# A change to a kernel

A Trainium2 kernel in Tile for eight cores. Each change is traced through the code before it is run; then its result is given, and at the end why.

## The inputs

From the reference program:

~~~python
kernel_name = 'mk_conv_attn_hybrid_d2_conv_nchw128_c48a10'
~~~

The reference program's inputs, by name, type and shape, before any split over the cores:

~~~text
x: bfloat16 [4, 128, 64, 64]
L0_conv_norm_w: bfloat16 [128]
L0_conv_norm_b: bfloat16 [128]
L0_conv_Wq: bfloat16 [128, 128]
L0_conv_bq: bfloat16 [128]
L0_conv_Wk: bfloat16 [128, 128]
L0_conv_bk: bfloat16 [128]
L0_conv_Wv: bfloat16 [128, 128]
L0_conv_bv: bfloat16 [128]
L0_conv_Wo: bfloat16 [128, 128]
L0_conv_bo: bfloat16 [128]
L1_attn_W_kv: bfloat16 [2048, 128]
L1_attn_q_proj: bfloat16 [8, 128]
L1_ffn_router_w: bfloat16 [128, 8]
L1_ffn_router_b: bfloat16 [8]
L1_ffn_expert_w: bfloat16 [8, 128, 128]
L1_ffn_expert_b: bfloat16 [8, 128]
~~~

## The kernel

This version passes the check below. Lines that stand in the diff are not repeated here, as marked.

~~~python
import ml_dtypes
import numpy as np
import concourse.bass as bass
from concourse import mybir
ACT = mybir.ActivationFunctionType
OP = mybir.AluOpType
AX = mybir.AxisListType
BF = mybir.dt.bfloat16
F32 = mybir.dt.float32
U32 = mybir.dt.uint32
GROUPS = [list(range(8))]
C = 128
UNITS = [512, 512, 512, 256, 256]
BIG = 1.0e30
def input_shard_spec():
    return {"x": (("core_a", "core_b"), None, None, None)}
def sparse_row(h):
    return 32 * (h // 2) + h % 2
def const_tables():
    ident = np.eye(128, dtype=np.float32)
    gmat = np.kron(np.eye(32, dtype=np.float32), np.full((4, 4), 0.25, np.float32))
    hm = np.zeros((128, 2), np.float32)
    for h in range(8):
        hm[sparse_row(h), h % 2] = 1.0
    iota = np.tile(np.arange(8, dtype=np.float32), (128, 1))
    f = np.concatenate([ident, gmat, iota], axis=1)
    up = np.triu(np.ones((128, 128), np.float32))
    sel = np.zeros((128, 8, 128), np.float32)
    for e in range(8):
        sel[e, e, :] = 1.0
    b = np.concatenate([ident, up, 8.0 * up, np.full((128, 128), 8.0, np.float32), sel.reshape(128, 1024), hm], axis=1)
    pm = np.zeros((8, 128, 4, 8), np.float32)
    for p in range(8):
        for r in range(8):
            same = r // 2 == p // 2
            cur = same and p % 2 == 1 and r % 2 == 0
            pm[p, :, 0, r] = 1.0 if same else 0.0
            pm[p, :, 1, r] = 1.0 if cur else 0.0
            pm[p, :, 2, r] = 0.0 if same else -BIG
            pm[p, :, 3, r] = 0.0 if cur else -BIG
    return f, b.astype(ml_dtypes.bfloat16), pm.reshape(8 * 128, 32)
def kernel(tc, ins, outs):
    nc = tc.nc
    out = outs[0].rearrange("b c h w -> c b (h w)")
    x = ins["x"].rearrange("b c h w -> c (b h w)")
    pid = nc.sync.partition_id()
    NU = len(UNITS)
    starts = [sum(UNITS[:i]) for i in range(NU)]
    ftab, btab, ptab = const_tables()
    ftab_d = nc.inline_tensor(ftab, name="ftab")
    btab_d = nc.inline_tensor(btab, name="btab")
    ptab_d = nc.inline_tensor(ptab, name="ptab")
    with (
        tc.tile_pool(name="const", bufs=1) as cp,
        tc.tile_pool(name="work", bufs=2) as wp,
        tc.tile_pool(name="psum", bufs=1, space=bass.MemoryType.PSUM) as pp,
# ... lines 57 to 67 stand in the diff
            nc.sync.dma_start(xk[:, i * 512:(i + 1) * 512], x[:, i * 512:(i + 1) * 512])
        wq, wk, wv, wo = [cp.tile([128, 128], BF, name=n) for n in ("wq", "wk", "wv", "wo")]
        for t, n in ((wq, "Wq"), (wk, "Wk"), (wv, "Wv"), (wo, "Wo")):
            nc.scalar.dma_start(t[:], ins["L0_conv_" + n][:, :])
        ft = cp.tile([128, 264], F32, name="ft")
        bt = cp.tile([128, 4 * 128 + 1024 + 2], BF, name="bt")
        nc.scalar.dma_start(bt[:], btab_d[:, :])
        nc.scalar.dma_start(ft[:], ftab_d[:, :])
        for i in range(NU):
            q0, n = starts[i], UNITS[i]
            nc.sync.dma_start(xq[:, q0:q0 + n], x[:, bass.ds((pid % 2) * n + 2 * q0, n)])
        pm = cp.tile([128, 4, 8], F32, name="pm")
        nc.sync.dma_start(pm[:].rearrange("p a b -> p (a b)"), ptab_d[bass.ds(pid * 128, 128), :])
        idf, gmat, iota = ft[:, 0:128], ft[:, 128:256], ft[:, 256:264]
        idb, triu, tri8, ones8 = (bt[:, 128 * i:128 * i + 128] for i in range(4))
        sel = bt[:, 512:1536].rearrange("p (e f) -> p e f", e=8)
        hmask = bt[:, 1536:1538]
        vecs_b = cp.tile([128, 8], BF, name="vecs_b")
        cols = ("norm_w", "norm_b", "bq", "bv")
        for i, n in enumerate(cols):
            nc.scalar.dma_start(vecs_b[:, i:i + 1], ins["L0_conv_" + n].rearrange("(p o) -> p o", o=1))
        bo_r = cp.tile([1, 128], BF, name="bo_r")
        nc.scalar.dma_start(bo_r[:], ins["L0_conv_bo"].rearrange("(o p) -> o p", o=1))
        wkv = cp.tile([128, 8, 2, 128], BF, name="wkv")
        nc.scalar.dma_start(wkv[:], ins["L1_attn_W_kv"].rearrange("(h d k) c -> d h k c", h=8, k=2))
        qp = cp.tile([8, 128], BF, name="qp")
        nc.scalar.dma_start(qp[:], ins["L1_attn_q_proj"][:, :])
        rw_b = cp.tile([128, 8], BF, name="rw_b")
        nc.scalar.dma_start(rw_b[:], ins["L1_ffn_router_w"][:, :])
        rb_b = cp.tile([128, 8], BF, name="rb_b")
        nc.scalar.dma_start(rb_b[:], ins["L1_ffn_router_b"].rearrange("(o e) -> o e", o=1).broadcast_to([128, 8]))
        ew = cp.tile([128, 8, 128], BF, name="ew")
        nc.scalar.dma_start(ew[:], ins["L1_ffn_expert_w"].rearrange("e d c -> d e c"))
        eb = cp.tile([8, 128], BF, name="eb")
        nc.scalar.dma_start(eb[:], ins["L1_ffn_expert_b"][:, :])
        nhalf = cp.tile([128, 4], F32, name="nhalf")
        nc.vector.memset(nhalf[:], -0.5)
        ones1 = cp.tile([1, 128], BF, name="ones1")
        nc.vector.memset(ones1[:], 1.0)
        vecs = cp.tile([128, 8], F32, name="vecs")
        nc.vector.tensor_copy(vecs[:, 0:4], vecs_b[:, 0:4])
        nw, nb_ = vecs[:, 0:1], vecs[:, 1:2]
        st = cp.tile([128, 8, 6], F32, name="st")
        for i in range(8):
            nc.vector.bn_stats(st[:, i, :], xk[:, i * 512:(i + 1) * 512])
        mv = cp.tile([128, 2], F32, name="mv")
        nc.vector.bn_aggr(mv[:], st[:].rearrange("p a b -> p (a b)"))
        m2 = cp.tile([128, 2], F32, name="m2")
        nc.vector.tensor_copy(m2[:, 0:1], mv[:, 0:1])
        nc.vector.scalar_tensor_tensor(out=m2[:, 1:2], in0=mv[:, 0:1], scalar=mv[:, 0:1], in1=mv[:, 1:2], op0=OP.mult, op1=OP.add)
        gps = ps_w()
        nc.tensor.matmul(gps[:, 0:2], lhsT=gmat, rhs=m2[:], start=True, stop=True)
        gs = cp.tile([128, 8], F32, name="gs")
        nc.vector.tensor_copy(gs[:, 0:2], gps[:, 0:2])
        nc.vector.tensor_tensor(out=gs[:, 2:3], in0=gs[:, 0:1], in1=gs[:, 0:1], op=OP.mult)
        nc.vector.scalar_tensor_tensor(out=gs[:, 3:4], in0=gs[:, 1:2], scalar=1e-5, in1=gs[:, 2:3], op0=OP.add, op1=OP.subtract)
        nc.gpsimd.tensor_tensor(out=gs[:, 4:5], in0=gs[:, 3:4], in1=nhalf[:, 0:1], op=OP.pow)
        av = cp.tile([128, 4], F32, name="av")
        nc.vector.tensor_tensor(out=av[:, 0:1], in0=gs[:, 4:5], in1=nw, op=OP.mult)
        nc.vector.tensor_tensor(out=av[:, 1:2], in0=gs[:, 0:1], in1=av[:, 0:1], op=OP.mult)
        nc.vector.tensor_tensor(out=av[:, 2:3], in0=nb_, in1=av[:, 1:2], op=OP.subtract)
        a_c, b_c = av[:, 0:1], av[:, 2:3]
        wT = cp.tile([128, 3, 128], BF, name="wT")
        tp = ps_w(BF)
        for i, w in enumerate((wq, wk, wv)):
            nc.tensor.transpose(tp[:, i * 128:(i + 1) * 128], w[:], idb)
        nc.scalar.copy(wT[:].rearrange("p a b -> p (a b)"), tp[:, 0:384])
        SC = 128.0 ** -0.5
        mp = ps_w()
        nc.tensor.matmul(mp[:, 0:128], lhsT=wT[:, 0, :], rhs=wT[:, 1, :], start=True, stop=True)
        nc.tensor.matmul(mp[:, 128:256], lhsT=wT[:, 2, :], rhs=wo[:], start=True, stop=True)
        msb = cp.tile([128, 128], F32, name="msb")
        wvo = cp.tile([128, 128], F32, name="wvo")
        nc.scalar.copy(msb[:], mp[:, 0:128])
        nc.scalar.copy(wvo[:], mp[:, 128:256])
        ga = cp.tile([128, 128], BF, name="ga")
        va = cp.tile([128, 128], BF, name="va")
        nc.vector.tensor_scalar(out=ga[:], in0=msb[:], scalar1=a_c, scalar2=SC, op0=OP.mult, op1=OP.mult)
        nc.vector.tensor_scalar(out=va[:], in0=wvo[:], scalar1=a_c, scalar2=None, op0=OP.mult)
        bb = cp.tile([128, 128], F32, name="bb")
        nc.vector.tensor_copy(bb[:], b_c.broadcast_to([128, 128]))
        bvb = cp.tile([128, 128], BF, name="bvb")
        nc.vector.tensor_copy(bvb[:], vecs_b[:, 3:4].broadcast_to([128, 128]))
        cps = ps_w()
        nc.tensor.matmul(cps[:, 0:128], lhsT=bb[:], rhs=wvo[:], start=True, stop=False)
        nc.tensor.matmul(cps[:, 0:128], lhsT=bvb[:], rhs=wo[:], start=False, stop=False)
        nc.tensor.matmul(cps[:, 0:128], lhsT=ones1[:], rhs=bo_r[:], start=False, stop=True)
        nc.tensor.matmul(cps[:, 128:129], lhsT=msb[:], rhs=b_c, start=True, stop=False)
        nc.tensor.matmul(cps[:, 128:129], lhsT=wT[:, 1, :], rhs=vecs_b[:, 2:3], start=False, stop=True)
        crow = cp.tile([128, 128], F32, name="crow")
        nc.vector.tensor_copy(crow[:], cps[:, 0:128])
        qb = cp.tile([128, 1], F32, name="qb")
        nc.vector.tensor_scalar(out=qb[:], in0=cps[:, 128:129], scalar1=a_c, scalar2=SC, op0=OP.mult, op1=OP.mult)
        qt = cp.tile([128, 2048], BF, name="qt")
        def make_q(i):
            p = ps_w()
            nc.tensor.matmul(p[:], lhsT=ga[:], rhs=xq[:, i * 512:(i + 1) * 512], start=True, stop=True)
            nc.scalar.activation(qt[:, i * 512:(i + 1) * 512], p[:], ACT.Identity, scale=a_c, bias=qb[:])
        va_all = cp.tile([128, 32, 130], BF, name="va_all")
        nc.gpsimd.memset(va_all[:, :, 128:129], 1.0)
        def make_v(g):
            p = ps_w()
            for k in range(4):
                nc.tensor.matmul(p[:, k * 128:(k + 1) * 128], lhsT=xk[:, (4 * g + k) * 128:(4 * g + k + 1) * 128], rhs=va[:], start=True, stop=True)
            nc.vector.tensor_tensor(
                out=va_all[:, 4 * g:4 * g + 4, 0:128], in0=p[:].rearrange("p (a b) -> p a b", a=4),
                in1=crow[:].unsqueeze(1).broadcast_to([128, 4, 128]), op=OP.add,
            )
        make_q(0)
        for g in range(8):
            make_v(g)
        xqT = cp.tile([128, 16, 128], BF, name="xqT")
        def make_xt(i):
            p = ps_w(BF)
            for k in range(4):
                nc.tensor.transpose(p[:, k * 128:(k + 1) * 128], xq[:, (4 * i + k) * 128:(4 * i + k + 1) * 128], idb)
            nc.vector.tensor_copy(xqT[:, 4 * i:4 * i + 4, :].rearrange("p a b -> p (a b)"), p[:])
        wkT = cp.tile([128, 8, 128], BF, name="wkT")
        wvT = cp.tile([128, 8, 128], BF, name="wvT")
        qsel = cp.tile([128, 8, 32], BF, name="qsel")
        rwf = cp.tile([128, 8], F32, name="rwf")
        rbf = cp.tile([128, 8], F32, name="rbf")
        def make_w2():
            for kv, dst in ((0, wkT), (1, wvT)):
                for g in range(2):
# ... lines 193 to 198 stand in the diff
            nc.vector.memset(qsel[:], 0.0)
            for i in range(2):
                nc.vector.tensor_scalar(
                    out=qsel[:].rearrange("p (j i) m -> p j i m", i=2)[:, :, i, i],
                    in0=p[:, 0:8].rearrange("p (j i) -> p j i", i=2)[:, :, i], scalar1=1.0, scalar2=None, op0=OP.mult,
# ... lines 204 to 209 stand in the diff
            nc.gpsimd.memset(t[:], 0.0)
        ebase = cp.tile([128, 4], F32, name="ebase")
        nc.vector.memset(ebase[:], float(np.e))
        mrun = cp.tile([128, 1], F32, name="mrun0")
# ... lines 214 to 251 stand in the diff
                nc.vector.bn_stats(s6[:, c, :], t[:, c, :])
            for c in range(nch):
                nc.vector.bn_aggr(mvt[:, c, :], s6[:, c, :])
            ve = wp.tile([128, 4], F32, name="ve" + tag)
# ... lines 256 to 261 stand in the diff
                )
        def bcast_all(dst, src):
            with tc.collective(replica_groups=GROUPS, shared_outs=[dst], sems=1) as cc:
                (rv,) = cc.sems
                cc.remote_dma_broadcast_einops(dst, src, remote_sem=rv, repeat="R p f -> S p R f")
                cc.wait_inc(rv, 16, acquire=[dst])
        def chain(i):
            nonlocal mrun, wrun
# ... lines 270 to 300 stand in the diff
            nc.vector.tensor_reduce(out=mx[:], in_=mm[:], axis=AX.X, op=OP.max)
            mprev = wp.tile([128, 1], F32, name="mprev")
            nc.vector.tensor_tensor(out=mprev[:], in0=mx[:, 1:2], in1=mrun[:], op=OP.max)
# ... lines 304 to 331 stand in the diff
                nc.tensor.matmul(pu[:, c * 8:(c + 1) * 8], lhsT=tri8, rhs=eTf[:, c, :], start=c == 0, stop=True)
            for c2 in range(nch):
                nc.tensor.matmul(pu[:, 32:40], lhsT=ones8, rhs=eTf[:, c2, :], start=c2 == 0, stop=c2 == nch - 1)
            for c in range(nch):
                for h in range(8):
                    nc.tensor.matmul(pu[:, 64 + c * 8 + h:65 + c * 8 + h], lhsT=vs[:, c, h * 128:(h + 1) * 128], rhs=eTf[:, c, h:h + 1], start=True, stop=True)
            us = wp.tile([128, 96], F32, name="us")
            blk = wp.tile([128, 16], F32, name="blk")
            nc.vector.tensor_copy(us[:, 64:64 + 8 * nch], pu[:, 64:64 + 8 * nch])
            nc.vector.tensor_reduce(out=blk[:, 0:8], in_=us[:, 64:64 + 8 * nch].rearrange("p (c h) -> p h c", c=nch), axis=AX.X, op=OP.add)
            nc.vector.tensor_copy(blk[:, 8:16], pu[:, 32:40])
# ... lines 343 to 348 stand in the diff
                tmp = wp.tile([128, 8, 16], F32, name="wtmp", tag="wtmp")
                nc.vector.tensor_tensor(out=tmp[:], in0=ball[:], in1=pm[:, row, :].unsqueeze(2).broadcast_to([128, 8, 16]), op=OP.mult)
                ts = wp.tile([128, 16], F32, name="wts", tag="wts")
                nc.vector.tensor_reduce(out=ts[:], in_=tmp[:].rearrange("p r f -> p f r"), axis=AX.X, op=OP.add)
                nc.vector.tensor_tensor(out=dst[:], in0=ts[:], in1=wrun[:], op=OP.add)
            wrun = wnew
            uf = wp.tile([128, 4, 8], F32, name="uf")
            nc.vector.tensor_tensor(out=uf[:, 0:nch], in0=us[:, 0:8 * nch].rearrange("p (c h) -> p c h", c=nch), in1=wprev[:, 8:16].unsqueeze(1).broadcast_to([128, nch, 8]), op=OP.add)
            rf = wp.tile([128, 4, 8], F32, name="rf")
# ... lines 358 to 364 stand in the diff
            nc.vector.tensor_copy(rsum[:, 0:n], pr[:, 0:n])
# ... lines 366 to 387 stand in the diff
                            pa[:, k * 256:(k + 1) * 256].rearrange("p (i t) -> p i t", i=2), lhsT=e[32 * j:32 * j + 32, c * 128:(c + 1) * 128],
# ... lines 389 to 420 stand in the diff
            nc.vector.tensor_tensor(out=lg[:, 0:nch], in0=pl[:, 0:8 * nch].rearrange("p (c e) -> p c e", c=nch), in1=rbf[:].unsqueeze(1).broadcast_to([128, nch, 8]), op=OP.add)
            mx = wp.tile([128, 4, 8], F32, name="mx8")
            ix = wp.tile([128, 4, 8], U32, name="ix8")
            for c in range(nch):
                nc.vector.max(out=mx[:, c, :], in_=lg[:, c, :])
                nc.vector.max_index(out=ix[:, c, :], in_max=mx[:, c, :], in_values=lg[:, c, :])
            d = wp.tile([128, 4], F32, name="d12")
# ... lines 428 to 433 stand in the diff
            sd = wp.tile([128, 4], F32, name="sd")
            nc.vector.tensor_scalar(out=sd[:, 0:nch], in0=ed[:, 0:nch], scalar1=1.0, scalar2=None, op0=OP.add)
            nc.vector.reciprocal(out=g[:, 0:nch, 0], in_=sd[:, 0:nch])
            nc.vector.tensor_tensor(out=g[:, 0:nch, 1], in0=g[:, 0:nch, 0], in1=ed[:, 0:nch], op=OP.mult)
            oh = wp.tile([128, 2, 4, 8], F32, name="oh")
            for k in range(2):
                nc.vector.tensor_tensor(out=oh[:, k, 0:nch], in0=iota.unsqueeze(1).broadcast_to([128, nch, 8]), in1=ixf[:, 0:nch, k:k + 1].broadcast_to([128, nch, 8]), op=OP.is_equal)
# ... lines 441 to 458 stand in the diff
                nc.vector.tensor_tensor(
# ... lines 460 to 504 stand in the diff
~~~

## The check

Each version is built for the chip and then run in the instruction-level simulator with its race detector on. The run must end, and the outputs must be finite and agree with the reference within bounds. A version can fail by a data race, a semaphore race, a deadlock, NaN or inf, wrong values, a read of memory that it has not written, or a refusal by the build. The simulator fills memory that was never written with NaN and refuses most reads of bytes that still belong to an earlier tile. Tile gives a tile its slot at its first write; tiles of one tag take their slots in the order in which the code first writes them, while other ready work may be reordered; a deadlock over slots is found when the kernel is built.

## Change 1, to the kernel above

~~~diff
--- before.py
+++ after.py
@@ -57,11 +57,13 @@
     ):
         tail = [False, 0]
         def ps_w(dt=F32):
+            return pp.tile([128, 512], dt, name="w", tag="w", bufs=1)
+        def ps_v(dt=F32):
             if tail[0]:
                 tail[1] += 1
-                if tail[1] % 2:
-                    return pp.tile([128, 512], dt, name="s", tag="s", bufs=3)
-            return pp.tile([128, 512], dt, name="w", tag="w", bufs=3)
+                if tail[1] % 3:
+                    return pp.tile([128, 512], dt, name="s", tag="s", bufs=2)
+            return pp.tile([128, 512], dt, name="v", tag="v", bufs=1)
         xk = cp.tile([128, 4096], BF, name="xk")
         xq = cp.tile([128, 2048], BF, name="xq")
         for i in range(8):
@@ -193,6 +195,7 @@
                     p = ps_w(BF)
                     for k in range(4):
                         nc.tensor.transpose(p[:, k * 128:(k + 1) * 128], wkv[:, 4 * g + k, kv, :], idb)
+                    yield
                     nc.vector.tensor_copy(dst[:, 4 * g:4 * g + 4, :].rearrange("p a b -> p (a b)"), p[:])
             p = ps_w(BF)
             nc.tensor.transpose(p[:, 0:8], qp[:], idb[0:8, 0:8])
@@ -204,6 +207,11 @@
                 )
             nc.vector.tensor_copy(rwf[:], rw_b[:])
             nc.vector.tensor_copy(rbf[:], rb_b[:])
+            for k in range(1, 4):
+                yield
+                make_q(k)
+                yield
+                make_xt(k)
         r0s = [cp.tile([128, 4, 4, 32], BF, name="r0_%d" % k) for k in range(2)]
         w0s = [cp.tile([128, 4, 4, 32], BF, name="w0_%d" % k) for k in range(2)]
         for t in r0s + w0s:
@@ -214,38 +222,7 @@
         nc.vector.memset(mrun[:], -BIG)
         wrun = cp.tile([128, 16], F32, name="wrun0")
         nc.vector.memset(wrun[:], 0.0)
-        t1s = {}
-        def stage1(i):
-            q0, n = starts[i], UNITS[i]
-            nk, nch = 512 // n, n // 128
-            o = pp.tile([128, 2, 2, 256], F32, name="o", tag="o", bufs=1)
-            q = qt[:, q0:q0 + n]
-            for g in range(32 // nk):
-                s = pp.tile([128, 512], F32, name="s", tag="s", bufs=3)
-                for k in range(nk):
-                    kt = g * nk + k
-                    nc.tensor.matmul(s[:, k * n:(k + 1) * n], lhsT=xk[:, kt * 128:(kt + 1) * 128], rhs=q, start=True, stop=True)
-                p = wp.tile([128, 512], BF, name="p", tag="p", bufs=14)
-                nc.scalar.activation(p[:], s[:], ACT.Exp)
-                for k in range(nk):
-                    kt = g * nk + k
-                    for c in range(nch):
-                        nc.tensor.matmul(
-                            o[:, c // 2, c % 2, 0:129], lhsT=p[:, k * n + c * 128:k * n + (c + 1) * 128], rhs=va_all[:, kt, 0:129],
-                            start=kt == 0 and c % 2 == 0, stop=kt == 31, skip_group_check=True,
-                        )
-                yield g
-            nh = (nch + 1) // 2
-            rinv = wp.tile([128, 4], F32, name="rinv")
-            nc.vector.reciprocal(out=rinv[:, 0:nch].rearrange("p (a b) -> p a b", a=nh), in_=o[:, 0:nh, :, 128])
-            t1 = wp.tile([128, 4, 128], F32, name="t1", bufs=3)
-            for c in range(nch):
-                nc.vector.scalar_tensor_tensor(
-                    out=t1[:, c, :], in0=o[:, c // 2, c % 2, 0:128], scalar=rinv[:, c:c + 1], in1=xqT[:, q0 // 128 + c, :],
-                    op0=OP.mult, op1=OP.add,
-                )
-            t1s[i] = t1
-        def layer_norm(t, z, tag, nch):
+        def ln_stats(t, tag, nch):
             s6 = wp.tile([128, 4, 6], F32, name="s6" + tag)
             mvt = wp.tile([128, 4, 2], F32, name="mv" + tag)
             for c in range(nch):
@@ -256,6 +233,8 @@
             nc.vector.tensor_scalar(out=ve[:, 0:nch], in0=mvt[:, 0:nch, 1], scalar1=1e-5, scalar2=None, op0=OP.add)
             rs = wp.tile([128, 4], F32, name="rs" + tag)
             nc.gpsimd.tensor_tensor(out=rs[:, 0:nch], in0=ve[:, 0:nch], in1=nhalf[:, 0:nch], op=OP.pow)
+            return mvt, rs
+        def ln_apply(t, z, mvt, rs, nch):
             for c in range(nch):
                 nc.vector.tensor_scalar(
                     out=z[:, c, :], in0=t[:, c, :], scalar1=mvt[:, c, 0:1], scalar2=rs[:, c:c + 1], op0=OP.subtract, op1=OP.mult,
@@ -270,31 +249,68 @@
             q0, n = starts[i], UNITS[i]
             nch = n // 128
             hp = 512 // n
-            t1 = t1s[i]
+            o = os_.pop(i)
+            nh = (nch + 1) // 2
+            rinv = wp.tile([128, 4], F32, name="rinv")
+            nc.vector.reciprocal(out=rinv[:, 0:nch].rearrange("p (a b) -> p a b", a=nh), in_=o[:, 0:nh, :, 128])
+            t1 = wp.tile([128, 4, 128], F32, name="t1", bufs=3)
+            for c in range(nch):
+                nc.vector.scalar_tensor_tensor(
+                    out=t1[:, c, :], in0=o[:, c // 2, c % 2, 0:128], scalar=rinv[:, c:c + 1], in1=xqT[:, q0 // 128 + c, :],
+                    op0=OP.mult, op1=OP.add,
+                )
+            mv1, rs1 = ln_stats(t1, "a", nch)
+            yield
+            yield
             z = wp.tile([128, 4, 128], BF, name="z1")
-            layer_norm(t1, z, "a", nch)
+            ln_apply(t1, z, mv1, rs1, nch)
+            yield
             pz = ps_w(BF)
             for c in range(nch):
                 nc.tensor.transpose(pz[:, c * 128:(c + 1) * 128], z[:, c, :], idb)
             zT = wp.tile([128, 512], BF, name="zT")
             nc.vector.tensor_copy(zT[:, 0:n], pz[:, 0:n])
-            yield "ln1"
+            yield
             ks = wp.tile([128, 8, n], BF, name="ks", tag="ks", bufs=2)
-            for h in range(0, 8, hp):
-                pk = ps_w()
-                for k in range(hp):
-                    nc.tensor.matmul(pk[:, k * n:(k + 1) * n], lhsT=wkT[:, h + k, :], rhs=zT[:, 0:n], start=True, stop=True)
-                nc.scalar.activation(ks[:, h:h + hp, :].rearrange("p a b -> p (a b)"), pk[:], ACT.Silu)
-            sp = ps_w()
-            for ii in range(2):
-                for j in range(4):
-                    nc.tensor.matmul(sp[32 * j:32 * j + 32, 0:n], lhsT=qsel[:, 2 * j + ii, :], rhs=ks[:, 2 * j + ii, :], start=ii == 0, stop=ii == 1, tile_position=(0, 32 * j))
-            mloc = wp.tile([128, 1], F32, name="mloc")
-            nc.vector.tensor_reduce(out=mloc[:], in_=sp[:, 0:n], axis=AX.X, op=OP.max)
+            vs = wp.tile([128, nch, 1024], BF, name="vs", tag="vs", bufs=2)
+            work = [("k", h) for h in range(0, 8, hp)] + [("v", q) for q in range(2 * nch)]
+            nk = 8 // hp
             ssb = wp.tile([128, 512], F32, name="ssb")
-            nc.vector.tensor_copy(ssb[:, 0:n], sp[:, 0:n])
-            mall = wp.tile([128, 8, 1], F32, name="mall")
-            bcast_all(mall[:], mloc[:])
+            mcum = wp.tile([128, 512], F32, name="mcum")
+            df = wp.tile([128, 512], F32, name="df")
+            def front(item):
+                kind, idx = item
+                p = ps_w()
+                if kind == "k":
+                    for k in range(hp):
+                        nc.tensor.matmul(p[:, k * n:(k + 1) * n], lhsT=wkT[:, idx + k, :], rhs=zT[:, 0:n], start=True, stop=True)
+                else:
+                    c, g = idx // 2, idx % 2
+                    nc.tensor.matmul(p[:], lhsT=zT[:, c * 128:(c + 1) * 128], rhs=wvT[:, 4 * g:4 * g + 4, :].rearrange("p a b -> p (a b)"), start=True, stop=True)
+                return p
+            def back(item, p):
+                kind, idx = item
+                if kind == "k":
+                    nc.scalar.activation(ks[:, idx:idx + hp, :].rearrange("p a b -> p (a b)"), p[:], ACT.Silu)
+                else:
+                    c, g = idx // 2, idx % 2
+                    nc.scalar.activation(vs[:, c, g * 512:(g + 1) * 512], p[:], ACT.Silu)
+            p = front(work[0])
+            for k, item in enumerate(work):
+                pn = front(work[k + 1]) if k + 1 < len(work) else None
+                back(item, p)
+                p = pn
+                if k == nk + 1:
+                    sp = ps_v()
+                    for ii in range(2):
+                        for j in range(4):
+                            nc.tensor.matmul(sp[32 * j:32 * j + 32, 0:n], lhsT=qsel[:, 2 * j + ii, :], rhs=ks[:, 2 * j + ii, :], start=ii == 0, stop=ii == 1, tile_position=(0, 32 * j))
+                    mloc = wp.tile([128, 1], F32, name="mloc")
+                    nc.vector.tensor_reduce(out=mloc[:], in_=sp[:, 0:n], axis=AX.X, op=OP.max)
+                    mall = wp.tile([128, 8, 1], F32, name="mall")
+                    bcast_all(mall[:], mloc[:])
+                    nc.vector.tensor_copy(ssb[:, 0:n], sp[:, 0:n])
+                yield "silu" if k + 1 < len(work) else "silu_end"
             mm = wp.tile([128, 2, 8], F32, name="mm")
             nc.vector.tensor_tensor(out=mm[:], in0=pm[:, 2:4, :], in1=mall[:].rearrange("p r o -> p o r").broadcast_to([128, 2, 8]), op=OP.add)
             mx = wp.tile([128, 2], F32, name="mx")
@@ -304,28 +320,21 @@
             mnew = wp.tile([128, 1], F32, name="mnew")
             nc.vector.tensor_tensor(out=mnew[:], in0=mx[:, 0:1], in1=mrun[:], op=OP.max)
             mrun = mnew
-            vs = wp.tile([128, nch, 1024], BF, name="vs", tag="vs", bufs=2)
-            for c in range(nch):
-                for g in range(2):
-                    pv = ps_w()
-                    nc.tensor.matmul(pv[:], lhsT=zT[:, c * 128:(c + 1) * 128], rhs=wvT[:, 4 * g:4 * g + 4, :].rearrange("p a b -> p (a b)"), start=True, stop=True)
-                    nc.scalar.activation(vs[:, c, g * 512:(g + 1) * 512], pv[:], ACT.Silu)
-            yield "silu"
-            mcum = wp.tile([128, 512], F32, name="mcum")
             nc.vector.tensor_tensor_scan(out=mcum[:, 0:n], data0=ssb[:, 0:n], data1=ssb[:, 0:n], initial=mprev[:], op0=OP.max, op1=OP.max)
-            df = wp.tile([128, 512], F32, name="df")
             nc.vector.tensor_tensor(out=df[:, 0:n], in0=ssb[:, 0:n], in1=mcum[:, 0:n], op=OP.subtract)
-            yield "scan"
+            yield
+            yield
             e = wp.tile([128, 512], BF, name="e")
             nc.scalar.activation(e[:, 0:n], df[:, 0:n], ACT.Exp)
-            yield "e"
-            pe = ps_w(BF)
+            yield
+            pe = ps_v(BF)
             for c in range(nch):
                 nc.tensor.transpose(pe[:, c * 128:(c + 1) * 128], e[:, c * 128:(c + 1) * 128], idb)
             eT = wp.tile([128, 4, 4, 2], BF, name="eT")
             nc.vector.tensor_copy(eT[:, 0:nch], pe[:, 0:n].rearrange("p (c j k) -> p c j k", c=nch, j=4)[:, :, :, 0:2])
             eTf = eT[:].rearrange("p c j i -> p c (j i)")
-            pu = ps_w()
+            yield
+            pu = ps_v()
             for c in range(nch):
                 for c2 in range(c):
                     nc.tensor.matmul(pu[:, c * 8:(c + 1) * 8], lhsT=ones8, rhs=eTf[:, c2, :], start=c2 == 0, stop=False)
@@ -343,6 +352,9 @@
             ball = wp.tile([128, 8, 16], F32, name="ball")
             bcast_all(ball[:], blk[:])
             nc.vector.tensor_copy(us[:, 0:8 * nch], pu[:, 0:8 * nch])
+            yield
+            yield
+            yield
             wprev = wp.tile([128, 16], F32, name="wprev")
             wnew = wp.tile([128, 16], F32, name="wnew")
             for row, dst in ((1, wprev), (0, wnew)):
@@ -358,7 +370,8 @@
             nc.vector.reciprocal(out=rf[:, 0:nch], in_=uf[:, 0:nch])
             r0, w0 = r0s[i % 2], w0s[i % 2]
             nc.vector.tensor_copy(r0[:, 0:nch, :, 0:2], rf[:, 0:nch].rearrange("p c (j i) -> p c j i", i=2))
-            pr = ps_w(BF)
+            yield
+            pr = ps_v(BF)
             for c in range(nch):
                 nc.tensor.transpose(pr[:, c * 128:(c + 1) * 128], r0[:, c].rearrange("p j k -> p (j k)"), idb)
             rsum = wp.tile([128, 512], BF, name="rsum")
@@ -366,22 +379,36 @@
             rbd = wp.tile([128, 2, 512], BF, name="rbd")
             for ii in range(2):
                 nc.vector.tensor_scalar(out=rbd[:, ii, 0:n], in0=rsum[:, 0:n], scalar1=hmask[:, ii:ii + 1], scalar2=None, op0=OP.mult)
+            yield
             wc = wp.tile([128, 4, 8], F32, name="wc")
             nc.vector.tensor_copy(wc[:, 0, :], wprev[:, 0:8])
             for c in range(1, nch):
                 nc.vector.tensor_tensor(out=wc[:, c, :], in0=wc[:, c - 1, :], in1=us[:, 64 + (c - 1) * 8:64 + c * 8], op=OP.add)
             nc.vector.tensor_copy(w0[:, 0:nch, :, 0:2], wc[:, 0:nch].rearrange("p c (j i) -> p c j i", i=2))
-            pw = ps_w(BF)
+            pw = ps_v(BF)
             for c in range(nch):
                 nc.tensor.transpose(pw[:, c * 128:(c + 1) * 128], w0[:, c].rearrange("p j k -> p (j k)"), idb)
             wT_ = wp.tile([128, 512], BF, name="wT_")
             nc.vector.tensor_copy(wT_[:, 0:n], pw[:, 0:n])
-            yield "sums"
-            po = ps_w()
+            yield
+            po = pp.tile([128, 512], F32, name="acc", tag="acc", bufs=1)
+            first = True
+            todo = []
+            def flush():
+                nonlocal first
+                for c, j, am_ in todo:
+                    oc = po[:, c * 128:(c + 1) * 128]
+                    if j == 0:
+                        nc.tensor.matmul(oc, lhsT=rsum[:, c * 128:(c + 1) * 128], rhs=wT_[:, c * 128:(c + 1) * 128], start=first, stop=False, skip_group_check=True)
+                        first = False
+                    for i2 in range(2):
+                        h = 2 * j + i2
+                        nc.tensor.matmul(oc, lhsT=am_[:, c % 2, i2, :], rhs=vs[:, c, h * 128:(h + 1) * 128], start=False, stop=h == 7, skip_group_check=True)
+                todo.clear()
             for cp_ in range(nch // 2):
-                am = wp.tile([128, 4, 2, 2, 128], BF, name="am")
                 for j in range(4):
-                    pa = ps_w()
+                    am = wp.tile([128, 2, 2, 128], BF, name="am", bufs=3)
+                    pa = ps_v()
                     for k in range(2):
                         c = 2 * cp_ + k
                         nc.tensor.matmul(
@@ -389,32 +416,32 @@
                             rhs=rbd[32 * j:32 * j + 32, :, c * 128:(c + 1) * 128], start=True, stop=True, tile_position=(32 * j, 0),
                         )
                     nc.vector.tensor_tensor(
-                        out=am[:, j].rearrange("p k i t -> p (k i) t"), in0=pa[:].rearrange("p (h t) -> p h t", h=4),
+                        out=am[:].rearrange("p k i t -> p (k i) t"), in0=pa[:].rearrange("p (h t) -> p h t", h=4),
                         in1=triu.unsqueeze(1).broadcast_to([128, 4, 128]), op=OP.mult,
                     )
-                    yield "am"
-                for k in range(2):
-                    c = 2 * cp_ + k
-                    oc = po[:, c * 128:(c + 1) * 128]
-                    nc.tensor.matmul(oc, lhsT=rsum[:, c * 128:(c + 1) * 128], rhs=wT_[:, c * 128:(c + 1) * 128], start=True, stop=False)
-                    for h in range(8):
-                        nc.tensor.matmul(oc, lhsT=am[:, h // 2, k, h % 2, :], rhs=vs[:, c, h * 128:(h + 1) * 128], start=False, stop=h == 7)
+                    flush()
+                    todo.extend((2 * cp_ + k, j, am) for k in range(2))
+                    yield
+            flush()
             t2 = wp.tile([128, 4, 128], F32, name="t2")
             nc.vector.tensor_tensor(out=t2[:, 0:nch], in0=po[:, 0:n].rearrange("p (c f) -> p c f", c=nch), in1=t1[:, 0:nch], op=OP.add)
-            yield "attn"
-            z = wp.tile([128, 4, 128], F32, name="z2")
-            layer_norm(t2, z, "b", nch)
+            mv2, rs2 = ln_stats(t2, "b", nch)
             t2b = wp.tile([128, 4, 128], BF, name="t2b")
             nc.vector.tensor_copy(t2b[:, 0:nch], t2[:, 0:nch])
-            pz = ps_w()
+            yield
+            yield
+            z = wp.tile([128, 4, 128], F32, name="z2")
+            ln_apply(t2, z, mv2, rs2, nch)
+            yield
+            pz = ps_v()
             for c in range(nch):
                 nc.tensor.transpose(pz[:, c * 128:(c + 1) * 128], z[:, c, :], idf)
             zTf = wp.tile([128, 512], F32, name="zTf")
             nc.vector.tensor_copy(zTf[:, 0:n], pz[:, 0:n])
             zT = wp.tile([128, 512], BF, name="z2T")
             nc.vector.tensor_copy(zT[:, 0:n], zTf[:, 0:n])
-            yield "ln2"
-            pl = ps_w()
+            yield
+            pl = ps_v()
             for c in range(nch):
                 nc.tensor.matmul(pl[:, c * 8:(c + 1) * 8], lhsT=zTf[:, c * 128:(c + 1) * 128], rhs=rwf[:], start=True, stop=True)
             lg = wp.tile([128, 4, 8], F32, name="lg")
@@ -428,6 +455,7 @@
             nc.vector.tensor_tensor(out=d[:, 0:nch], in0=mx[:, 0:nch, 1], in1=mx[:, 0:nch, 0], op=OP.subtract)
             ed = wp.tile([128, 4], F32, name="ed")
             nc.gpsimd.tensor_tensor(out=ed[:, 0:nch], in0=ebase[:, 0:nch], in1=d[:, 0:nch], op=OP.pow)
+            yield
             ixf = wp.tile([128, 4, 2], F32, name="ixf")
             nc.vector.tensor_copy(ixf[:, 0:nch], ix[:, 0:nch, 0:2])
             g = wp.tile([128, 4, 2], F32, name="g12")
@@ -441,18 +469,19 @@
                 nc.vector.tensor_tensor(out=oh[:, k, 0:nch], in0=oh[:, k, 0:nch], in1=g[:, 0:nch, k:k + 1].broadcast_to([128, nch, 8]), op=OP.mult)
             pt = wp.tile([128, 4, 8], BF, name="pt")
             nc.vector.tensor_tensor(out=pt[:, 0:nch], in0=oh[:, 0, 0:nch], in1=oh[:, 1, 0:nch], op=OP.add)
-            pq = ps_w(BF)
+            yield
+            pq = ps_v(BF)
             for c in range(nch):
                 nc.tensor.transpose(pq[0:8, c * 128:(c + 1) * 128], pt[:, c, :], idb)
             pT = wp.tile([8, 512], BF, name="pT")
             nc.vector.tensor_copy(pT[:, 0:n], pq[0:8, 0:n])
-            yield "router"
-            pf = ps_w()
+            yield
+            pf = pp.tile([128, 512], F32, name="fin", tag="fin", bufs=1)
             nc.tensor.matmul(pf[:, 0:n], lhsT=eb[:], rhs=pT[:, 0:n], start=True, stop=False)
             for c in range(nch):
                 nc.tensor.matmul(pf[:, c * 128:(c + 1) * 128], lhsT=t2b[:, c, :], rhs=idb, start=False, stop=False)
-            for e_ in range(0, 8, hp):
-                pb = ps_w()
+            def gate(e_):
+                pb = ps_v()
                 for k in range(hp):
                     nc.tensor.matmul(pb[:, k * n:(k + 1) * n], lhsT=sel[0:8, e_ + k, :], rhs=pT[:, 0:n], start=True, stop=True)
                 xe = wp.tile([128, 512], BF, name="xe", tag="xe", bufs=3)
@@ -460,45 +489,99 @@
                     out=xe[:].rearrange("p (k t) -> p k t", k=hp), in0=pb[:].rearrange("p (k t) -> p k t", k=hp),
                     in1=zT[:, 0:n].unsqueeze(1).broadcast_to([128, hp, n]), op=OP.mult,
                 )
+                return xe
+            def expert(e_, xe):
                 for k in range(hp):
                     nc.tensor.matmul(pf[:, 0:n], lhsT=ew[:, e_ + k, :], rhs=xe[:, k * n:(k + 1) * n], start=False, stop=e_ + k == 7)
-                yield "xe"
+            xe = None
+            for e_ in range(0, 8, hp):
+                xn = gate(e_)
+                if xe is not None:
+                    expert(e_ - hp, xe)
+                xe = xn
+                yield
+            expert(8 - hp, xe)
             ob = wp.tile([128, n], BF, name="ob", tag="ob")
             nc.vector.tensor_copy(ob[:], pf[:, 0:n])
             oall = wp.tile([128, 8, n], BF, name="oall", tag="oall")
             bcast_all(oall[:], ob[:])
             for b in range(4):
                 nc.sync.dma_start(out[:, b, 2 * q0:2 * q0 + 2 * n], oall[:, 2 * b:2 * b + 2, :].rearrange("p r f -> p (r f)"))
-        rel = ((0, "ln1"), (9, "silu"), (11, "scan"), (12, "e"), (14, "sums"), (18, "attn"), (23, "ln2"), (27, "router"), (31, "end"))
-        events = {}
-        ends, tot = [], 0
-        for i in range(NU):
-            tot += 32 * UNITS[i] // 512
-            ends.append(tot)
-            for off, lab in rel:
-                events.setdefault(tot + off, []).append((i, lab))
-        setup = {2: [lambda: make_xt(0)], 4: [make_w2]}
-        for k in range(1, 4):
-            setup.setdefault(5 + 4 * k, []).append(lambda k=k: make_q(k))
-            setup.setdefault(7 + 4 * k, []).append(lambda k=k: make_xt(k))
-        chains = {}
-        def run_to(i, label):
-            if i not in chains:
-                chains[i] = chain(i)
-            for y in chains[i]:
-                if y == label:
-                    return
-        with tc.manual_schedule(engines={mybir.EngineType.Activation}):
-            tick = 0
-            for i in range(NU):
-                for _ in stage1(i):
-                    for f in setup.get(tick, []):
-                        f()
-                    for u, lab in sorted(events.get(tick, [])):
-                        run_to(u, lab)
-                    tick += 1
+        ends = [sum(UNITS[:i + 1]) // 16 for i in range(NU)]
+        os_ = {}
+        ticks = [(i, g) for i in range(NU) for g in range(32 * UNITS[i] // 512)]
+        s_tiles, av_queue, active = {}, [], []
+        def emit_s(t):
+            if t >= len(ticks):
+                return
+            i, g = ticks[t]
+            q0, n = starts[i], UNITS[i]
+            nk = 512 // n
+            s = pp.tile([128, 512], F32, name="s", tag="s", bufs=2)
+            for k in range(nk):
+                kt = g * nk + k
+                nc.tensor.matmul(s[:, k * n:(k + 1) * n], lhsT=xk[:, kt * 128:(kt + 1) * 128], rhs=qt[:, q0:q0 + n], start=True, stop=True)
+            s_tiles[t] = s
+        def emit_exp(t):
+            p = wp.tile([128, 512], BF, name="p", tag="p", bufs=18)
+            nc.scalar.activation(p[:], s_tiles.pop(t)[:], ACT.Exp)
+            av_queue.append((t, p))
+        def emit_av():
+            t, p = av_queue.pop(0)
+            i, g = ticks[t]
+            n = UNITS[i]
+            nk, nch = 512 // n, n // 128
+            if g == 0:
+                os_[i] = pp.tile([128, 2, 2, 256], F32, name="o", tag="o", bufs=1)
+            o = os_[i]
+            for k in range(nk):
+                kt = g * nk + k
+                for c in range(nch):
+                    nc.tensor.matmul(
+                        o[:, c // 2, c % 2, 0:129], lhsT=p[:, k * n + c * 128:k * n + (c + 1) * 128], rhs=va_all[:, kt, 0:129],
+                        start=kt == 0 and c % 2 == 0, stop=kt == 31, skip_group_check=True,
+                    )
+            if g == 32 // nk - 1:
+                active.append(chain(i))
+                advance(active[-1])
+        def advance(g):
+            try:
+                return next(g)
+            except StopIteration:
+                active.remove(g)
+                return "done"
+        def advance_all(skip=None):
+            lab = None
+            for g in list(active):
+                if g is not skip and advance(g) == "silu":
+                    lab = g
+            return lab
+        LAG = 12
+        E = mybir.EngineType
+        with tc.manual_schedule(engines={E.Activation, E.PE, E.DVE, E.Pool}):
+            make_xt(0)
+            active.append(make_w2())
+            emit_s(0)
+            for t in range(len(ticks)):
+                emit_s(t + 1)
+                emit_exp(t)
+                g = advance_all()
+                if g is not None:
+                    step = 0
+                    while True:
+                        if av_queue:
+                            emit_av()
+                        if step % 2:
+                            assert advance_all(skip=g) is None
+                        step += 1
+                        if advance(g) == "silu_end":
+                            break
+                i_t = ticks[t][0]
+                left = ends[i_t] - 1 - t
+                while len(av_queue) > max(1, min(LAG, left)):
+                    emit_av()
+            while av_queue:
+                emit_av()
             tail[0] = True
-            while tick <= max(events):
-                for u, lab in sorted(events.get(tick, [])):
-                    run_to(u, lab)
-                tick += 1
+            while active:
+                advance_all()
~~~

### Trace

1. The diff, hunk by hunk.
   - `ps_w`: tag "w", bufs 3 to 1. New `ps_v`: tag "v" bufs=1, and in the tail mostly tag "s" bufs=2.
   - `make_w2` becomes a generator with a `yield` while `p` is held; it now also calls `make_q(1..3)` and `make_xt(1..3)`.
   - `stage1` goes. `layer_norm` splits into `ln_stats` and `ln_apply`.
   - `chain` head: reads `o`, makes `t1`, and runs a front/back pipeline over `ks` and `vs`; `sp` moves to `ps_v`.
   - Middle: more yields; `pe`, `pu`, `pr`, `pw` on `ps_v`.
   - `po`: tag "acc" bufs=1, deferred `flush`; `am` becomes four small tiles per pair, bufs=3.
   - End: `pf` on tag "fin" bufs=1; `gate` and `expert` are pipelined.
   - Driver: `emit_s`, `emit_exp`, `emit_av`, LAG 12, `p` bufs 18, manual schedule on four engines.

2. PSUM space. Before: w 3, s 3, and o, which is 2*2*256*4 = 4096 bytes, 2 banks; total 8. Now: w 1, v 1, s 2, o 2, acc 1, fin 1; total 8. The Trainium skill gives 8 banks of 2 KiB, so it fits exactly. SBUF: `p` grows by 4*1024 bytes; `am` goes from 2*4096 to 3*1024. The net is 1024 bytes less.

3. Setup with one "w" slot. `gps` is read into `gs` before `tp`; `tp` into `wT` before `mp`; `mp` into `msb` and `wvo` before `cps`; `cps` into `crow` and `qb` before `make_q(0)`. Each `make_v` reads its tile before the next. No printed setup tile is read after the next "w" tile is first written.

4. `make_w2` holds `p` over a yield. Does another `ps_w` come in between? `active` holds only this generator then, and the driver uses tag "s" between. It has 4 yields in the transposes plus 6, so it ends at about t=10. `emit_s(32)` at t=31 is the first reader of `qt` columns 512 on, and `make_q(1)` is long done. `make_q(3)` covers 1536:2048, units 3 and 4. This closes.

5. The suspicious pipeline: `pn = front(work[k + 1])` comes before `back(item, p)`, with one "w" slot. Does the second front wait on something behind itself? TensorE order: front(0), front(1), front(2). ScalarE order: back(0), back(1). front(1) needs the slot of front(0), released by back(0). back(0) is on ScalarE and needs only front(0) and earlier ScalarE work, whose inputs were emitted earlier. So the waits run front(0), back(0), front(1), back(1): no cycle if order is held per engine. The overlap is lost, not correctness. A single order across all engines would deadlock here, but `engines={...}` names per-engine sequences; the scheduler's body is not printed.

6. The queue by hand. Ends are 32, 64, 96, 112, 128. At t=31, left=0, so the queue keeps [31]. It then grows; at t=43 its length is 13 > 12 and tick 31's AV is emitted, starting chain 0. The first advance reads `o`, so the AV of tick 32 (first write of the new `o`) follows those reads in emission. Advance 5, the first "silu", falls at t=47. The queue holds 13; 15 loop trips empty it, and no unit ends inside.

7. Later chains. Chain 1 starts at t=75, silu at 79. Chain 2: at t=103 the length is 9 > 8, so it starts there; silu at 107 with 6 queued, [102..107], none a unit's end. Chain 3 starts at 119, silu at 123 with 6 queued. Chain 4 starts after t=127. No two chains are in silu in one main-loop tick, so `assert advance_all(skip=g) is None` holds. Other chains during silu are past their `pz = ps_w(BF)`, so nobody else wants "w".

8. "acc" and "fin" with one slot each: can a younger chain claim one before the older finishes? Counting advances after silu, chain 2 allocates `po` at 11 and reads it at 19; chain 2 is at 16 at t=123 and gains 3 in chain 3's loop, so it finishes there. Chain 3 allocates `po` at tail round 7. Chain 2's `pf` spans 26 to 34, tail rounds 3 to 11; chain 3's `pf` comes at its advance 22, tail round 18. Chain 4's silu takes 8 rounds in the tail, which puts it 15 behind chain 3. Both close.

9. SBUF slots with three chains alive. `t1` has three slots. `vs` and `ks` have two: chain 4 writes from tail round 4, and chain 2's last `vs` read was at t=123. `e` of chain 2 is also done at 123, before chain 3 writes its own at 126. `z2T` of chain 2 lives to about round 10 and chain 3's starts at round 14. `mrun` is replaced at the first advance after silu and `wrun` at the eighth, in chain order. No cycle here.

10. "v" with one slot: does a tile survive a yield? `sp` is read by `mloc` and `ssb` in the same step; `pu` by three copies before the next yield; `pe`, `pr`, `pw`, `pa`, `pz`, `pl`, `pq`, `pb` at once. At `k == nk + 1` (9 of 16 items, or 5 of 8) all `ks` backs are emitted, so `sp` reads written data.

11. Accumulation in `po`. Only c=0, j=0 has `start=first` True. The Trainium skill's PSUM page says such a matmul clears the bits of the whole bank over the written quadrants, and later matmuls overwrite clear columns. With M=128 all quadrants are cleared; columns of c=1..3 are written first with clear bits, then added to. A later start would destroy sums, but none occurs. `todo` holds only the current `am`, so three slots suffice. The last `flush()` precedes `t2`.

12. Experts. For hp=1, gates run 0..7, experts 0..6 in the loop, then `expert(7, xe)`; for hp=2, 0, 2, 4, then 6. All eight are added once. At most two `xe` are live of three. `gate` sees the rebound `zT` (z2T), while `front` ran earlier with the first one.

13. AV order. `start=kt == 0 and c % 2 == 0` clears one bank of `o` per pair, as in the removed code. `p` peaks near 13 queued, under 18. Is the score slot free? `emit_s(t + 1)` needs the exp of t-1, already emitted.

14. Collectives. Each `bcast_all` has the same code order on all cores, and its source is written before it. The engine of `wait_inc` is not printed; no reversed order shows.

15. Weighing. No fault was found. The riskiest access is the write in `front(work[k + 1])` into the sole "w" slot; `back(item, p)`, on another engine and dependent only on the earlier front, frees it. What remains is the unseen scheduler and collectives under manual order, where a deadlock would be the first candidate. The forecast is a pass.

Verdict before the run: it passes the check (chance of passing: 75 in 100).

### Result

The version passed the check.

## Why change 1 passed

A near version deadlocked:

~~~text
concourse.bass_interp.DeadlockException: Deadlock detected!
Tile acc_2874 (needed by I-2893, InstMatmult from kernel.py::402) is waiting for a slot of tag 'acc' (without tag= or offset=, a tile's tag is its name) of pool 'psum' (bufs=1); all of that tag's slots are held by acc_2785.
If the tiles on a line above must be live at the same time, raise bufs= for their tag or give some of them another tag.
Core 0, ins I-2894, InstMatmult from kernel.py::406 deadlocked waiting for instruction I-2893, InstMatmult from kernel.py::402 to start in instruction I-2894
[cut]
~~~

From that version to this one:

~~~diff
--- before.py
+++ after.py
@@ -58,5 +58,5 @@
         tail = [False, 0]
         def ps_w(dt=F32):
-            return pp.tile([128, 512], dt, name="w", tag="w", bufs=2)
+            return pp.tile([128, 512], dt, name="w", tag="w", bufs=1)
         def ps_v(dt=F32):
             if tail[0]:
@@ -477,5 +477,5 @@
             nc.vector.tensor_copy(pT[:, 0:n], pq[0:8, 0:n])
             yield
-            pf = pp.tile([128, 512], F32, name="acc", tag="acc", bufs=1)
+            pf = pp.tile([128, 512], F32, name="fin", tag="fin", bufs=1)
             nc.tensor.matmul(pf[:, 0:n], lhsT=eb[:], rhs=pT[:, 0:n], start=True, stop=False)
             for c in range(nch):
~~~

The easiest place to break is the tail, where `po` of one chain and `pf` of an older chain are alive together.

Recount: chain 2 ends its silu at t=107 and chain 3 at t=123, so in tail round r they make advances 23+r and 4+r after silu. Chain 2 first writes `pf` at advance 26 and reads it into `ob` at 34, rounds 3 to 11. Chain 3 calls the tile for `po` at advance 11, but the first `flush()` is empty, so its first write comes at 12, round 8. The lives overlap. `name="fin", tag="fin", bufs=1` gives `pf` its own slot, so that write does not wait for `pf` to be read.

In the near version `pf` also had `tag="acc"`. The message shows acc_2874, needed by I-2893, waiting for acc_2785. By line count I-2893 is the matmul with `start=first` in `flush`; by the recount the waiter is chain 3's `po` and the holder is chain 2's `pf`, the only older "acc" tile with uses still to come at that write. Chain 2's remaining `expert` matmuls stand behind I-2893 on TensorE in the manual order, so `ob` never frees the slot.

The rule comes from the message and the code: one slot, and the holder's last uses queued behind the waiter. Going from two "w" slots to one pays for the bank: 1+1+2+2+1+1 = 8.

On a chip. No chip run of this version is shown, and a pass in the simulator leaves that open.

The trace in hindsight. The forecast was right. Step 8 decided it: separate tags, with the rounds of `po` and `pf`. It never noted that chain 2's `pf` (rounds 3 to 11) overlaps chain 3's `po`, which is why "fin" must differ from "acc" while that tag has one slot; step 15 ranked the single "w" slot above that. Steps 5 and 14 rested on the unprinted scheduler and collectives; the pass settles for the checker that the front/back order over one "w" slot does not deadlock. The doubt about `wait_inc` closes by a settled fact: by default it holds no engine and delays later accesses to the buffers in `acquire=`.

To carry over. When a manually ordered kernel interleaves chains that share one-slot PSUM tags, tabulate each tile's first write and last read per round across all chains, and where a first write falls between another holder's first write and its last use, check that this last use neither is queued behind that write on its engine nor needs work that is.
